# A change to a kernel

A Trainium2 kernel in raw Bass. Each change is traced through the code before it is run; then its result is given, and at the end why.

## The inputs

The reference program's inputs, by name, type and shape:

~~~text
L0_attn_x: float32 [4, 512, 256]
L0_attn_Wq: float32 [256, 2048]
L0_attn_bq: float32 [2048]
L0_attn_Wk: float32 [256, 2048]
L0_attn_bk: float32 [2048]
L0_attn_Wv: float32 [256, 2048]
L0_attn_bv: float32 [2048]
L0_attn_Wo: float32 [2048, 256]
L0_attn_bo: float32 [256]
L0_ffn_w_router: float32 [256, 8]
L0_ffn_w_fc: float32 [8, 256, 256]
L0_ffn_w_proj: float32 [8, 256, 256]
L1_attn_w_qkv: float32 [256, 768]
L1_attn_w_out: float32 [256, 256]
L1_ffn_gate_w: float32 [256, 16]
L1_ffn_w1: float32 [16, 256, 176]
L1_ffn_w3: float32 [16, 256, 176]
L1_ffn_w2: float32 [16, 176, 256]
~~~

## The kernel

This version passes the check below. Parts that the changes do not touch are left out, as marked.

~~~python
from contextlib import ExitStack
import numpy as np
import concourse.bass as bass
from concourse import mybir
F32 = mybir.dt.float32
F32R = mybir.dt.float32r
BF16 = mybir.dt.bfloat16
I32 = mybir.dt.int32
ALU = mybir.AluOpType
ACT = mybir.ActivationFunctionType
AX = mybir.AxisListType
P = 128
BATCH, SEQ, DM = 4, 512, 256
TOKENS = BATCH * SEQ
TILES = TOKENS // P
BT = SEQ // P
# ... lines 17 to 19 left out
TRI = [P * i * (i + 1) // 2 for i in range(BT)]
CAUSAL = P * BT * (BT + 1) // 2
KEY_AT = [sum((BT - j) * P for j in range(k)) for k in range(BT)]
# ... lines 23 to 29 left out
class Memory:
# ... lines 31 to 34 left out
    def pair(self, name, shape):
# ... lines 36 to 40 left out
def both(pair, *index):
    return tuple(t[index] for t in pair)
def constants_phase(nc, x_dram, x_loaded, x_sb, ident, ident_bf, causal_bf):
    with ExitStack() as ctx:
# ... lines 45 to 48 left out
        def _(sp):
            for b in range(BATCH):
                sp.dma_start(x_sb[:, b * BT:(b + 1) * BT, :],
# ... lines 52 to 66 left out
LN_CHAIN = 2 * TILES + BATCH
def layernorm_phase(nc, tag, signals, call, x_sb, ident, xnT, xn_all=None, loads=None, x_loaded=None):
    with ExitStack() as ctx:
# ... lines 70 to 78 left out
        else:
            places = BATCH
            xn = xn_all[:, :, :].rearrange("p (b t) d -> p b t d", b=BATCH)
        turned = [m.ps(f"turned{i}") for i in range(4)]
        chain, var_ready, std_ready, scale_ready, xn_ready, turned_ready, high_ready, low_ready = signals
        chained, batches, turns = call * LN_CHAIN, call * BATCH, call * DK * BATCH
# ... lines 85 to 90 left out
        def _(dve):
            count = [chained]
            def statistics(b):
# ... lines 94 to 96 left out
                for t in tiles:
                    dve.bn_stats(stats[:, t, :], x_sb[:, t, :]).then_inc(chain, 1)
# ... lines 99 to 105 left out
                dve.tensor_scalar(std[:, cols], moments[:, cols, 1], LN_EPS, None, ALU.add).then_inc(var_ready, 1)
# ... lines 107 to 129 left out
            for b in range(1, BATCH):
                low_parts(b)
        @block.scalar
        def _(act):
# ... lines 134 to 137 left out
            def normalize(b):
# ... lines 139 to 141 left out
                for t in range(BT):
                    i = b * BT + t
                    last = act.activation(xn[:, b % places, t, :], x_sb[:, i, :], ACT.Identity, bias=offset[:, i:i + 1],
# ... lines 145 to 159 left out
            for b in range(1, BATCH):
                high_parts(b)
        @block.tensor
        def _(pe):
            for n in range(DK * BATCH):
# ... lines 165 to 173 left out
PAIRS = H0 // 2
UNITS = 2 * BATCH
CH = H0 * DH0 // P
QTOK = SEQ // CH
SCALE0 = float(np.float32(1.0) / np.sqrt(np.float32(DH0)))
# ... lines 179 to 208 stand in the diff
                n += 1
                s += job[0] != "O"
            numbered[slot, part] = rows
    return numbered
NUMBERED = {last: job_numbers(last) for last in (False, True)}
def index_of(kind, *where):
    return next(n for rows in NUMBERED[False].values() for job, n, _ in rows if job == (kind, *where))
class Attention0Loads:
# ... lines 217 to 226 left out
    def pair_weights(self, sp, Wk, Wv, Wo, p):
        for i, w in enumerate((Wk, Wv)):
            sp.dma_start(self.w_raw[:, i, :, :], w.rearrange("(k p) n -> p k n", p=P)[:, :, bass.ds(p * 2 * DH0, 2 * DH0)]).then_inc(self.weights_loaded, 16)
        sp.dma_start(self.w_raw[:, 2, :, :], Wo.rearrange("(h p) n -> p h n", p=P)[:, bass.ds(p * 2, 2), :]).then_inc(self.weights_loaded, 16)
# ... lines 231 to 238 left out
def attention0_phase(nc, loads, x_sb, xnT, ident, ident_bf, causal_bf, Wk, Wv, Wo):
    with ExitStack() as ctx:
        m = Memory(nc, ctx, "a0")
        wq = m.pair("wq", [P, DK, H0 * DH0])
        w_raw, bias_rows, bo_all, probs = loads.w_raw, loads.bias_rows, loads.bo_all, loads.probs
        wk = m.pair("wk", [P, DK, 2 * DH0])
        wv = m.pair("wv", [P, DK, 2 * DH0])
        wo = m.pair("wo", [P, 2, DM])
        bias_all = m.sb("bias_all", [P, 3, H0])
        bias_pair = m.sb("bias_pair", [P, 2, 2])
        qT = m.pair("qT", [P, BATCH * 2 * SEQ])
        kT = [m.pair(f"kT{i}", [P, 2 * SEQ]) for i in range(2)]
        vv = [m.pair(f"v{i}", [P, BT * 2 * DH0]) for i in range(2)]
        pT = m.pair("pT", [P, CAUSAL])
        oT = m.pair("oT", [P, 2, SEQ])
# ... lines 254 to 267 left out
        wk_split, wv_split, wo_split = m.sem("wk_split"), m.sem("wv_split"), m.sem("wo_split")
        bk_staged, bv_staged = m.sem("bk_staged"), m.sem("bv_staged")
        proj_ready, proj_high, proj_read = m.sem("proj_ready"), m.sem("proj_high"), m.sem("proj_read")
# ... lines 271 to 273 left out
        out_ready, out_high, out_read = m.sem("out_ready"), m.sem("out_high"), m.sem("out_read")
        SCORE_TILES = [[(0, 0), (2, P)], [(1, 0)], [(3, 0)]]
        STAT = {0: 0, 2: 1, 1: 2, 3: 3}
        STATS_OF_BANK = [(0, 2), (2, 3), (3, 4)]
# ... lines 278 to 284 stand in the diff
            return proj_bank[n % 2]
        assert len(PROLOGUE_JOBS) % 2 == 0 and STEP_JOBS % 2 == 0
        @block.sync
        def _(sp):
            with sp.Fori(1, PAIRS) as p:
# ... lines 290 to 292 left out
        def _(pool):
            def split_weights(i, pair, count, done):
                raw = w_raw[:, i, :, :].rearrange("p a n -> p (a n)")
                pool.tensor_tensor(pair[0][:, :, :].rearrange("p a n -> p (a n)"), raw, ones[:, 0:1].to_broadcast([P, 4 * DH0]),
                                   ALU.mult).then_inc(raw_high, 1)
                pool.wait_ge(raw_high, count + 1)
                pool.tensor_tensor(pair[1][:, :, :], w_raw[:, i, :, :], f32(pair[0][:, :, :]), ALU.subtract).then_inc(done, 1)
            def normalize(p, u):
                pool.wait_ge(inverse_ready, UNITS * p + u + 1)
                for i in range(BT):
                    rows = probs[u % 2][:, TRI[i]:TRI[i] + (i + 1) * P]
                    by = inverse[:, u % 2, STAT[i]:STAT[i] + 1]
                    if i == 0:
                        last = pool.tensor_tensor(rows, rows, by.to_broadcast([P, P]), ALU.mult)
                    else:
                        last = pool.tensor_scalar(rows, rows, by, 1.0, ALU.mult, ALU.mult)
# ... lines 309 to 315 stand in the diff
                        break
                    normalize(p, u)
                    if last:
                        continue
                    if u == 4:
# ... lines 321 to 327 stand in the diff
            pool.wait_ge(ones_ready, 1)
            pool.wait_ge(weights_loaded, 16 * 3)
            split_weights(0, wk, 0, wk_split)
            split_weights(1, wv, 1, wv_split)
            pool.wait_ge(bias_loaded, 16 * 4)
            pool.tensor_tensor(x_sb[:, :, :], x_sb[:, :, :], bo_all[:, :].rearrange("p (a d) -> p a d", a=1).to_broadcast([P, TILES, DM]),
                               ALU.add).then_inc(bo_added, 1)
            normalize(0, 0)
            step(0, False)
            with pool.Fori(1, PAIRS - 1) as p:
                step(p, False)
            step(PAIRS - 1, True)
        @block.tensor
        def _(pe):
            def project(job, p, n, p_of_data):
                kind, a, b = job
                bank = bank_of(n)
                if kind == "K":
                    for k in range(DK):
                        last = split_matmul(pe, bank[:, :], both(wk, slice(None), k, slice(b * DH0, (b + 1) * DH0)),
                                            both(xnT, slice(None), k, slice(a * SEQ, (a + 1) * SEQ)), k == 0, k == DK - 1)
                elif kind == "V":
                    for t in (2 * b, 2 * b + 1):
                        at = a * SEQ + t * P
                        for k in range(DK):
                            last = split_matmul(pe, bank[:, t % 2 * 256:t % 2 * 256 + 256],
                                                both(xnT, slice(None), k, slice(at, at + P)),
                                                both(wv, slice(None), k), k == 0, k == DK - 1)
                elif kind == "Q":
                    for c in (2 * a, 2 * a + 1):
                        for k in range(DK):
                            tokens = tuple(x[:, k, :].rearrange("p (b t) -> p b t", b=BATCH)[:, :, bass.ds(p_of_data * 2 * QTOK, 2 * QTOK)] for x in xnT)
                            out = bank[:, c % 2 * 256:c % 2 * 256 + 256].rearrange("p (b t) -> p b t", b=BATCH)
                            last = split_matmul(pe, out, both(wq, slice(None), k, slice(c * P, (c + 1) * P)),
                                                tokens, k == 0, k == DK - 1)
                else:
                    for t in (2 * b, 2 * b + 1):
                        for j in range(2):
                            last = split_matmul(pe, bank[:, t % 2 * 256:t % 2 * 256 + 256],
                                                both(oT, slice(None), j, slice(t * P, (t + 1) * P)),
                                                both(wo, slice(None), j), j == 0, j == 1)
# ... lines 369 to 374 stand in the diff
                b, j = divmod(u % UNITS, 2)
                for i, col in SCORE_TILES[bank]:
                    out = score_bank[bank][:, col:col + (i + 1) * P]
# ... lines 378 to 394 left out
            def slot(p, u, last=False):
                g = UNITS * p + u
                score = not (last and u == UNITS)
                pe.wait_ge(probs_ready, g)
                pe.wait_ge(turn_read, 3 * g - 3)
                turn(u - 1, 0)
# ... lines 401 to 407 stand in the diff
                    scores(u, 0)
                turn(u - 1, 1)
                if score:
                    pe.wait_ge(exp_done, 3 * g - 1)
                    scores(u, 1)
                    pe.wait_ge(exp_done, 3 * g)
# ... lines 414 to 420 stand in the diff
                jobs(p, u, 0, last)
                pe.wait_ge(turn_read, 3 * g - 1)
                weigh(u - 1, 1)
                jobs(p, u, 1, last)
                pe.wait_ge(turn_read, 3 * g)
                weigh(u - 1, 2)
# ... lines 427 to 443 stand in the diff
            pe.wait_ge(wk_split, 1)
            for n, job in enumerate(PROLOGUE_JOBS):
                if job[0] == "V":
                    pe.wait_ge(wv_split, 1)
                if job[0] == "Q":
                    pe.wait_ge(wq_split, 2 * job[1] * P // SEQ + 1)
                if n >= 2:
                    pe.wait_ge(proj_read, n - 1)
                project(job, 0, n, 0)
                if n == len(PROLOGUE_JOBS) - 3:
                    pe.wait_ge(proj_read, n + 1)
                    for bank in range(3):
                        scores(0, bank)
            step(0)
# ... lines 458 to 463 stand in the diff
            if kind == "K":
                return [(both(kT[a % 2], slice(None), slice(b * SEQ, (b + 1) * SEQ)), bank[:, :], bias_pair[:, 0, b:b + 1])]
            if kind == "V":
                return [(both(vv[a % 2], slice(None), slice(b * 512, (b + 1) * 512)), bank[:, :], None)]
            pieces = []
            for c in (2 * a, 2 * a + 1):
                out = tuple(x[:, :].rearrange("p (t c) -> p t c", c=CH)[:, :, c] for x in qT)
                pieces.append((out, bank[:, c % 2 * 256:c % 2 * 256 + 256], bias_all[:, 0, c:c + 1]))
            return pieces
        @block.scalar
        def _(act):
            def high(p, job, n, s):
                act.wait_ge(proj_ready, n_of(p, n) + 1)
                for out, src, bias in evacuation(job, n):
                    last = act.copy(out[0], src) if bias is None else act.activation(out[0], src, ACT.Identity, bias=bias)
                last.then_inc(proj_high, 1)
            def n_of(p, n):
# ... lines 481 to 487 stand in the diff
                for i, col in SCORE_TILES[bank]:
                    c = STAT[i]
                    last = act.activation(probs[u % 2][:, TRI[i]:TRI[i] + (i + 1) * P], score_bank[bank][:, col:col + (i + 1) * P],
                                          ACT.Exp, bias=shift[:, u % 2, c:c + 1], scale=SCALE0, accum_out=total[:, u % 2, c:c + 1])
                last.then_inc(exp_done, 1)
            def turned(p, u, group):
                g = UNITS * p + u
                act.wait_ge(turn_ready, 3 * g - 2 + group)
                at = KEY_AT[TURN_TILES[group][0]]
                width = sum((BT - k) * P for k in TURN_TILES[group])
                act.copy(pT[0][:, at:at + width], turn_bank[group % 2][:, 0:width]).then_inc(turn_high, 1)
            def slot(p, u, last=False):
                g = UNITS * p + u
                score = not (last and u == UNITS)
# ... lines 502 to 505 left out
                    exps(p, u, 1)
                turned(p, u, 2)
                if score:
# ... lines 509 to 522 stand in the diff
            act.wait_ge(bk_staged, 1)
            for n, job in enumerate(PROLOGUE_JOBS):
                if n < len(wq_loaded):
# ... lines 526 to 528 left out
                high(None, job, n, n)
                if n == len(PROLOGUE_JOBS) - 3:
# ... lines 531 to 533 left out
            with act.Fori(1, PAIRS - 1) as p:
                step(p)
            step(PAIRS - 1, True)
        @block.vector
        def _(dve):
            def low(p, job, n, s):
                dve.wait_ge(proj_high, (s if p is None else split_at(p, s)) + 1)
                for out, src, bias in evacuation(job, n):
                    if bias is None:
                        last = dve.tensor_tensor(out[1], src, f32(out[0]), ALU.subtract)
                    else:
                        last = dve.scalar_tensor_tensor(out[1], src, bias, f32(out[0]), ALU.add, ALU.subtract)
# ... lines 546 to 559 stand in the diff
                for i, col in SCORE_TILES[bank]:
                    c = STAT[i]
                    last = dve.reduce_max(peak[:, u % 2, c:c + 1], score_bank[bank][:, col:col + (i + 1) * P], AX.X)
# ... lines 563 to 566 left out
            def invert(p, u):
                g = UNITS * p + u
                dve.wait_ge(exp_done, 3 * g + 3)
                dve.reciprocal(inverse[:, u % 2, :], total[:, u % 2, :]).then_inc(inverse_ready, 1)
            def turned(p, u, group):
                g = UNITS * p + u
                dve.wait_ge(turn_high, 3 * g - 2 + group)
                at = KEY_AT[TURN_TILES[group][0]]
                width = sum((BT - k) * P for k in TURN_TILES[group])
                dve.tensor_tensor(pT[1][:, at:at + width], turn_bank[group % 2][:, 0:width],
                                  f32(pT[0][:, at:at + width]), ALU.subtract).then_inc(turn_read, 1)
            def slot(p, u, last=False):
                g = UNITS * p + u
                score = not (last and u == UNITS)
                turned(p, u, 0)
                if score:
                    peak_of(p, u, 0)
                turned(p, u, 1)
                if score:
# ... lines 586 to 591 stand in the diff
                    jobs(p, u, part, last)
                dve.wait_ge(out_high, g)
                j = (u - 1) % 2
# ... lines 595 to 604 stand in the diff
                        dve.wait_ge(bk_staged, p + 2)
                    slot(p, u, last)
            dve.wait_ge(bias_turned, 1)
            dve.tensor_copy(bias_all[:, :, :], turn_bank[0][:, 0:3 * H0]).then_inc(bias_done, 1)
            dve.wait_ge(bias_done, 1)
            dve.tensor_copy(bias_pair[:, 0, :], bias_all[:, 1, 0:2]).then_inc(bk_staged, 1)
            dve.wait_ge(bk_staged, 1)
            for n, job in enumerate(PROLOGUE_JOBS):
# ... lines 613 to 616 left out
                low(None, job, n, n)
                if n == len(PROLOGUE_JOBS) - 3:
                    for bank in range(3):
                        peak_of(0, 0, bank)
                    invert(0, 0)
            dve.wait_ge(bo_added, 1)
            step(0)
# ... lines 624 to 629 stand in the diff
def moe0_phase(nc, x_sb, xnT, ident, w_router, w_fc, w_proj):
    with ExitStack() as ctx:
        m = Memory(nc, ctx, "m0")
        router_raw = m.sb("router_raw", [P, DK, E0])
        router = m.pair("router", [P, DK, E0])
# ... lines 635 to 646 left out
        fc = [m.pair(f"fc{i}", [P, DK, DF0]) for i in range(2)]
        proj = [m.pair(f"proj{i}", [P, FK0, DM]) for i in range(2)]
        relu = m.sb("relu", [P, 2, SEQ])
        square = m.sb("square", [P, 2, SEQ])
        hT = [m.pair(f"hT{i}", [P, FK0, SEQ]) for i in range(2)]
# ... lines 652 to 668 left out
        def _(sp):
            sp.dma_start(router_raw[:, :, :], w_router.rearrange("(k p) e -> p k e", p=P)).then_inc(router_loaded, 16)
            def load(e, i, done):
                if not isinstance(done, int) or done > 0:
                    sp.wait_ge(split_done[i], done)
                for j, w in enumerate((w_fc, w_proj)):
                    src = w.rearrange("e (k p) n -> p e k n", p=P)[:, bass.ds(e, 1), :, :]
# ... lines 676 to 682 left out
        def _(pool):
# ... lines 684 to 687 left out
            def split_weights(i, p, count):
                pool.wait_ge(raw_loaded[i], 32 * (p + 1))
                for j, pair in enumerate((fc[i], proj[i])):
                    raw = w_raw[i][:, j, :]
                    high, low = (t[:, :, :].rearrange("p k n -> p (k n)") for t in pair)
                    pool.tensor_tensor(high, raw, ones[:, 0:1].to_broadcast([P, 2 * DM]), ALU.mult).then_inc(raw_high, 1)
                    pool.wait_ge(raw_high, 2 * count + j + 2)
                    last = pool.tensor_tensor(low, raw, f32(high), ALU.subtract)
                last.then_inc(split_done[i], 1)
            def step(p, last=False):
                for c in range(PER_STEP):
# ... lines 699 to 703 left out
                    if c == 1 and not (isinstance(p, int) and p == 0):
# ... lines 705 to 716 left out
        def _(pe):
# ... lines 718 to 728 left out
            def up(p, c):
                n = PER_STEP * p + c
                for i in range(FK0):
                    at = 2 * (c % 2) + i
                    if not isinstance(n, int) or n >= 2:
# ... lines 734 to 739 left out
            def down(p, c):
                n = PER_STEP * p + c
                pe.wait_ge(low_ready, FK0 * (n + 1))
                for half in range(2):
                    if not isinstance(n, int) or n >= 2:
                        pe.wait_ge(down_read, 2 * (n - 2) + half + 1)
                    elif n == 0:
                        pe.wait_ge(combine_ready, 1)
                    for t in (2 * half, 2 * half + 1):
                        for i in range(FK0):
                            last = split_matmul(pe, down_bank[2 * (c % 2) + half][:, t % 2 * DM:(t % 2 + 1) * DM],
# ... lines 751 to 753 left out
            def step(p):
                for c in range(PER_STEP):
# ... lines 756 to 760 left out
                    elif not isinstance(p, int) or p > 0:
# ... lines 762 to 767 left out
        def _(act):
# ... lines 769 to 775 left out
            def chunk(p, c):
                n = PER_STEP * p + c
                for i in range(FK0):
                    act.wait_ge(up_ready, FK0 * n + i + 1)
                    if not isinstance(n, int) or n >= 1:
                        act.wait_ge(square_ready, FK0 * (n - 1) + i + 1)
                    act.activation(relu[:, i, :], up_bank[2 * (c % 2) + i][:, :], ACT.Relu).then_inc(relu_ready, 1)
                for i in range(FK0):
                    act.wait_ge(square_ready, FK0 * n + i + 1)
                    if not isinstance(n, int) or n >= 2:
# ... lines 786 to 794 left out
        def _(dve):
# ... lines 796 to 818 left out
            mine(dve.tensor_scalar(share[:, 1, :], gap[:, :], 1.0, None, ALU.add))
# ... lines 820 to 824 left out
            dve.tensor_tensor(combine[:, :, :], hits[0], hits[1], ALU.add).then_inc(combine_ready, 1)
            def squares(p, c):
                n = PER_STEP * p + c
                for i in range(FK0):
                    dve.wait_ge(relu_ready, FK0 * n + i + 1)
                    if not isinstance(n, int) or n >= 1:
                        dve.wait_ge(low_ready, FK0 * (n - 1) + i + 1)
                    dve.tensor_tensor(square[:, i, :], up_bank[2 * (c % 2) + i][:, :], relu[:, i, :], ALU.mult).then_inc(square_ready, 1)
            def outputs(p, c):
                n = PER_STEP * p + c
                e = 2 * p + c // CHUNKS
                for half in range(2):
                    dve.wait_ge(down_ready, 2 * n + half + 1)
                    for t in (2 * half, 2 * half + 1):
                        tile = c % CHUNKS * BT + t
                        last = dve.scalar_tensor_tensor(x_sb[:, tile, :], down_bank[2 * (c % 2) + half][:, t % 2 * DM:(t % 2 + 1) * DM],
                                                        combine[:, tile, bass.ds(e, 1)], x_sb[:, tile, :], ALU.mult, ALU.add)
                    last.then_inc(down_read, 1)
            def step(p):
                for c in range(PER_STEP):
# ... lines 845 to 847 left out
                    elif not isinstance(p, int) or p > 0:
# ... lines 849 to 855 left out
HALF = P // DH1
HALVES = 2 * BATCH
# ... lines 858 to 866 left out
class Stacks:
# ... lines 868 to 873 left out
    def load(self, queue, s, loaded):
        for which, stack in enumerate((self.qs, self.ks)):
            for row, product in enumerate(PRODUCTS):
                src = self.parts_dram[which, product[which]].rearrange("b (f h d) t -> d (b f) h t", f=2, d=DH1)
                out = stack[row * DH1:(row + 1) * DH1, bass.ds((s % 2) * (HALF * SEQ), HALF * SEQ)]
                queue.dma_start(out.rearrange("p (a h t) -> p a h t", a=1, h=HALF), src[:, bass.ds(s, 1), :, :]).then_inc(loaded, 16)
STACK_DMAS = 2 * len(PRODUCTS)
def project1_phase(nc, loads, stacks, xnT, parts_dram, values):
    with ExitStack() as ctx:
        m = Memory(nc, ctx, "p1")
        raw, raw_loaded = loads.w_qkv, loads.qkv_loaded
        w = m.pair("w", [P, DK, 3 * DM])
        parts = m.sb("parts", [P, 4, 3, SEQ], BF16)
# ... lines 887 to 889 left out
        proj_ready, first, rest_ready, second, third = (m.sem(n) for n in ("proj_ready", "first", "rest_ready", "second", "third"))
# ... lines 891 to 894 left out
        QK = [(which, half) for half in range(2) for which in range(2)]
        @block.sync
        def _(sp):
            for n in range(4 * BATCH):
                b, (which, half) = n // 4, QK[n % 4]
                sp.wait_ge(third, n + 1)
                sp.wait_ge(second, n + 1)
                sp.dma_start(parts_dram[which, :, b, half * P:(half + 1) * P, :].rearrange("s r t -> r s t"),
                             parts[:, n % 4, :, :]).then_inc(stored[n % 4], 16)
            for i in range(4):
                sp.wait_ge(stored[i], 16 * BATCH)
# ... lines 906 to 910 left out
        def _(pe):
            pe.wait_ge(w_split, 1)
            for b in range(BATCH):
                for j in range(2):
# ... lines 915 to 921 left out
                    last.then_inc(proj_ready, 1)
                for j, (which, half) in enumerate(QK):
                    if b:
                        pe.wait_ge(rest_ready, 4 * (b - 1) + j + 1)
                    at = which * DM + half * P
# ... lines 927 to 929 left out
                    last.then_inc(proj_ready, 1)
        @block.scalar
        def _(act):
            def second_part(n):
                act.wait_ge(rest_ready, n + 1)
                act.copy(parts[:, n % 4, 1, :], rest[:, n % 3, :]).then_inc(second, 1)
            act.wait_ge(raw_loaded, 16)
            act.copy(w[0][:, :, :], raw[:, :, :]).then_inc(w_high, 1)
            for b in range(BATCH):
                for j in range(2):
                    act.wait_ge(proj_ready, PER_BATCH * b + j + 1)
                    for t in range(2):
                        out = values[:, 2 * b:2 * b + 2, 2 * j + t, :]
                        last = act.copy(out, bank[j][:, t * DM:(t + 1) * DM].rearrange("p (h d) -> p h d", h=2))
                    last.then_inc(values_read, 1)
                for j in range(4):
                    n = 4 * b + j
                    act.wait_ge(proj_ready, PER_BATCH * b + 2 + j + 1)
                    if n >= 4:
                        act.wait_ge(stored[n % 4], 16 * (n // 4))
                    act.copy(parts[:, n % 4, 0, :], bank[2 + j][:, :]).then_inc(first, 1)
                    if n:
                        second_part(n - 1)
            second_part(4 * BATCH - 1)
        @block.vector
        def _(dve):
            dve.wait_ge(w_high, 1)
            dve.tensor_tensor(w[1][:, :, :], raw[:, :, :], f32(w[0][:, :, :]), ALU.subtract).then_inc(w_split, 1)
            def third_part(n):
                dve.wait_ge(second, n + 1)
                dve.tensor_tensor(parts[:, n % 4, 2, :], rest[:, n % 3, :], parts[:, n % 4, 1, :], ALU.subtract).then_inc(third, 1)
            for n in range(4 * BATCH):
# ... lines 962 to 964 left out
                dve.tensor_tensor(rest[:, n % 3, :], bank[2 + n % 4][:, :], parts[:, n % 4, 0, :], ALU.subtract).then_inc(rest_ready, 1)
                if n:
                    third_part(n - 1)
            third_part(4 * BATCH - 1)
def attention1_phase(nc, loads, stacks, x_sb, values, ident, ident_bf, causal_bf):
    with ExitStack() as ctx:
# ... lines 971 to 975 left out
        w_pair = m.pair("w", [P, 2, DM])
        probs = [m.sb(f"probs{i}", [P, CAUSAL]) for i in range(4)]
        pT = [m.pair(f"pT{i}", [P, CAUSAL]) for i in range(2)]
        oT = m.pair("oT", [P, SEQ])
# ... lines 980 to 993 left out
        out_high, out_read = m.sem("out_high"), m.sem("out_read")
        proj_ready, proj_read = m.sem("proj_ready"), m.sem("proj_read")
# ... lines 996 to 1008 left out
        def _(pool):
            for t in placed:
                pool.memset(t[:, :].bitcast(F32), 0.0).then_inc(zeroed, 1)
            def normalize(s, u):
                pool.wait_ge(inverse_ready, HALF * s + u + 1)
                for i in range(BT):
                    rows = probs[u % 4][:, TRI[i]:TRI[i] + (i + 1) * P]
                    by = inverse[:, u % 2, STAT[i]:STAT[i] + 1]
                    if i == 0:
                        last = pool.tensor_tensor(rows, rows, by.to_broadcast([P, P]), ALU.mult)
                    else:
                        last = pool.tensor_scalar(rows, rows, by, 1.0, ALU.mult, ALU.mult)
# ... lines 1021 to 1025 left out
        def _(pe):
            def scores(s, u, bank):
                at = ((s + u // HALF) % 2) * (HALF * SEQ) + u % HALF * SEQ
                for i, col in SCORE_TILES[bank]:
                    out = score_bank[bank][:, col:col + (i + 1) * P]
                    pe.matmul(out, qs[:, bass.ds(at + i * P, P)], ks[:, bass.ds(at, (i + 1) * P)], start=True, stop=False)
# ... lines 1032 to 1046 left out
            def project(s, j):
                for t in (2 * j, 2 * j + 1):
                    last = split_matmul(pe, proj_bank[:, t % 2 * DM:(t % 2 + 1) * DM], both(oT, slice(None), slice(t * P, (t + 1) * P)),
                                        tuple(x[:, bass.ds(s % 2, 1), :].rearrange("p a d -> p (a d)") for x in w_pair), True, True)
                last.then_inc(proj_ready, 1)
            def slot(s, w, last=False):
# ... lines 1053 to 1055 left out
                first = isinstance(s, int) and s == 0
# ... lines 1057 to 1067 left out
                if w == 0 and not first:
                    pe.wait_ge(out_read, s)
                    project(s - 1, 0)
                if w == 1 and not first:
                    pe.wait_ge(proj_read, 2 * s - 1)
                    project(s - 1, 1)
# ... lines 1074 to 1076 left out
                for k in range(BT):
                    done = weigh(w, k)
                done.then_inc(weighed, 1)
# ... lines 1080 to 1091 left out
            for w in range(HALF):
                slot(0, w)
            with pe.Fori(1, HALVES - 1) as s:
                for w in range(HALF):
                    slot(s, w)
            for w in range(HALF):
                slot(HALVES - 1, w, last=True)
            pe.wait_ge(out_read, HALVES)
            project(HALVES - 1, 0)
            pe.wait_ge(proj_read, 2 * HALVES - 1)
            project(HALVES - 1, 1)
        @block.scalar
        def _(act):
# ... lines 1105 to 1119 left out
            def slot(s, w, last=False):
# ... lines 1121 to 1154 left out
        def _(dve):
            def place(s, half, count):
                heads = slice(half * HALF // 2, (half + 1) * HALF // 2)
                src = values[:, bass.ds(s, 1), :, :].rearrange("p a k (h d) -> p h (a k) d", h=HALF)[:, heads]
                high, low = (t[:, :].rearrange("p (h g) -> p h g", h=HALF)[:, heads, 0:BT * P].rearrange("p h (k c) -> p h k c", k=BT)[:, :, :, 0:DH1] for t in placed)
                dve.tensor_scalar(high, src, 1.0, None, ALU.mult).then_inc(placed_high, 1)
                dve.wait_ge(placed_high, count + 1)
                dve.tensor_tensor(low, src, f32(high), ALU.subtract).then_inc(values_placed, 1)
# ... lines 1163 to 1182 left out
            def add_projected(s, j):
                dve.wait_ge(proj_ready, 2 * s + j + 1)
                rows = x_sb[:, bass.ds(s // 2 * BT + 2 * j, 2), :].rearrange("p t d -> p (t d)")
                dve.tensor_tensor(rows, proj_bank[:, :], rows, ALU.add).then_inc(proj_read, 1)
            def slot(s, w, last=False):
# ... lines 1188 to 1211 left out
                if w == HALF - 1:
                    dve.wait_ge(out_high, s + 1)
                    dve.tensor_tensor(oT[1][:, :], out_bank[:, :], f32(oT[0][:, :]), ALU.subtract).then_inc(out_read, 1)
# ... lines 1215 to 1271 left out
def route1_phase(nc, loads, xnT, ident, slot_of, share, experts_of):
    with ExitStack() as ctx:
# ... lines 1274 to 1276 left out
        before = m.sb("before", [P, P], BF16)
# ... lines 1278 to 1349 left out
        def _(dve):
# ... lines 1351 to 1387 left out
            dve.tensor_tensor(hits_bf[:, :], hit[:, 0, :], hit[:, 1, :], ALU.add).then_inc(hits_ready, 1)
# ... lines 1389 to 1413 left out
def experts1_phase(nc, xn, slot_of, experts_of, rows_dram, outs_dram, rows_zeroed, w13, w2, w13_loaded, w2_loaded, ident):
    with ExitStack() as ctx:
        m = Memory(nc, ctx, "e1")
        rows = m.sb("rows", [P, RING1, DM])
# ... lines 1418 to 1463 left out
        def _(sp):
            def load(q, r):
# ... lines 1466 to 1468 left out
                sp.dma_start(rows[:, r % RING1, :], rows_dram[bass.ds(s * P, P), :]).then_inc(loaded[r % RING1], 16)
            def tile_step(q, r):
# ... lines 1471 to 1473 left out
                if exists(s - 2):
                    sp.wait_ge(out_ready, s - 1)
                    sp.dma_start(outs_dram[bass.ds((s - 2) * P, P), :], outs[:, (r - 2) % RING1, :]).then_inc(stored[(r - 2) % RING1], 16)
# ... lines 1477 to 1529 left out
        def _(act):
            for (high, low), load, count in pieces():
                act.wait_ge(load, count)
                act.copy(high, f32(low)).then_inc(w_high, 1)
# ... lines 1534 to 1557 left out
        def _(dve):
            for n, ((high, low), _, _) in enumerate(pieces()):
                dve.wait_ge(w_high, n + 1)
                dve.tensor_tensor(low, f32(low), f32(high), ALU.subtract).then_inc(w_split, 1)
# ... lines 1562 to 1578 left out
def combine1_phase(nc, x_sb, slot_of, share, outs_dram, out_dram):
    with ExitStack() as ctx:
        m = Memory(nc, ctx, "c1")
        picked = m.sb("picked", [P, 2, TILES, DM])
        gathered = [m.sem(f"gathered{b}") for b in range(BATCH)]
# ... lines 1584 to 1586 left out
        def _(pool):
            for t in range(TILES):
                for j in range(2):
                    pool.indirect_dma_start(picked[:, j, t, :], None, outs_dram[:, :],
                                            bass.IndirectOffsetOnAxis(ap=slot_of[:, j, t:t + 1], axis=0)).then_inc(gathered[t // BT], 16)
        @block.vector
        def _(dve):
            for b in range(BATCH):
                dve.wait_ge(gathered[b], 16 * 2 * BT)
                for j in range(2):
                    if j:
                        dve.wait_ge(first_added, BT * (b + 1))
                    for t in range(b * BT, (b + 1) * BT):
                        dve.scalar_tensor_tensor(x_sb[:, t, :], picked[:, j, t, :], share[:, j, t:t + 1], x_sb[:, t, :],
                                                 ALU.mult, ALU.add).then_inc(added if j else first_added, 1)
        @block.sync
        def _(sp):
            for b in range(BATCH):
                sp.wait_ge(added, BT * (b + 1))
                sp.dma_start(out_dram[b].rearrange("(t p) d -> p t d", p=P), x_sb[:, b * BT:(b + 1) * BT, :]).then_inc(stored, 16)
            sp.wait_ge(stored, 16 * BATCH)
def two_layers(nc, x, Wq, bq, Wk, bk, Wv, bv, Wo, bo, w_router, w_fc, w_proj, w_qkv, w_out, gate_w, w1, w3, w2, out):
    with ExitStack() as ctx:
        m = Memory(nc, ctx, "all")
        x_sb = m.sb("x", [P, TILES, DM])
# ... lines 1612 to 1622 left out
        x_loaded = [m.sem(f"x_loaded{b}") for b in range(BATCH)]
# ... lines 1624 to 1635 left out
        with ExitStack() as layer:
            l1 = Memory(nc, layer, "l1")
            values = l1.sb("values", [P, HALVES, BT, P])
# ... lines 1639 to 1661 left out
def kernel(**inputs):
# ... lines 1663 to 1668 left out
    for name in _INS:
        a = _np.ascontiguousarray(inputs[name])
        arrays[f"in_{name}_dram"] = a
        args.append(nc.dram_tensor(f"in_{name}_dram", a.shape, _mybir.dt.from_np(a.dtype), kind="ExternalInput").ap())
    for i, (shape, dtype) in enumerate(_OUTS):
        dt = _mybir.dt.from_np(_np.dtype(dtype))
        args.append(nc.dram_tensor(f"out_{i}_dram", shape, dt, kind="ExternalOutput").ap())
# ... lines 1676 to 1679 left out
~~~

## The check

Each version is built for the chip and then run in the instruction-level simulator with its race detector on. The run must end, and the outputs must be finite and agree with the reference within bounds. A version can fail by a data race, a semaphore race, a deadlock, NaN or inf, wrong values, a read of memory that it has not written, or a refusal by the build. The simulator fills memory that was never written with NaN and refuses most reads of bytes that still belong to an earlier tile. The race detector takes semaphore waits and drains, with what follows from them, as order. Queue order serves between TensorE's matmuls and transposes, except in the row-tile case below; on another engine it does not order a compute instruction's write after an earlier compute instruction's read, whatever the distance. It also counts as data races, when nothing orders them, two engines on one PSUM bank and 32-partition quadrant, reads included; two matmuls from different row tiles of one tiling mode into one bank and quadrant; and two Pool instructions in which different Q7 cores both read or both write the same 16 partitions, the cores being counted from each operand's start partition. A wait on an engine's compute instruction covers its earlier compute instructions. Most reads of SBUF or PSUM bytes last written under another tensor's name are refused, padding included.

## Change 1, to the kernel above

~~~diff
--- before.py
+++ after.py
@@ -179,30 +179,34 @@
 def step_jobs(last):
     jobs = {}
     for slot in range(1, UNITS + 1):
-        batch = (slot // 2 + 1) % BATCH
-        if last and slot >= UNITS - 2:
-            parts = [[], [], [], []]
-        elif slot % 2 == 0:
-            parts = [[], [("K", batch, 0)], [], [("K", batch, 1)]]
-        elif slot < UNITS - 1:
-            parts = [[], [("V", batch, 0)], [], [("V", batch, 1)]]
+        if slot % 2 == 0:
+            keys, values = (slot // 2 + 1) % BATCH, slot // 2 % BATCH
+            make_keys, make_values = not (last and slot >= UNITS - 2), not (last and slot == UNITS)
+            jobs[slot] = [[("V", values, 1)] * make_values, [("K", keys, 0)] * make_keys, [], [("K", keys, 1)] * make_keys]
         else:
-            q = [("Q", c, None) for c in range(CH // 2)]
-            parts = [q[:2], q[2:5], q[5:], [("V", batch, 0), ("V", batch, 1)]]
-        pair = (slot - 2) // 2
-        parts.append([] if slot % 2 else [("O", pair, 0), ("O", pair, 1)])
-        jobs[slot] = parts
+            done = (slot - 3) // 2 % BATCH
+            output = [("O", done, 0), ("O", done, 1)]
+            values = [("V", (slot // 2 + 1) % BATCH, 0)]
+            if slot < UNITS - 1:
+                jobs[slot] = [output, values, [], []]
+            elif last:
+                jobs[slot] = [output, [], [], []]
+            else:
+                q = [("Q", c, None) for c in range(CH // 2)]
+                jobs[slot] = [output, q[:3], q[3:6], q[6:] + values]
     return jobs
 JOBS = {last: step_jobs(last) for last in (False, True)}
 PROLOGUE_JOBS = [("K", 0, 0), ("K", 0, 1), ("V", 0, 0), ("V", 0, 1)] + \
     [("Q", c, None) for c in range(CH // 2)] + [("K", 1, 0), ("K", 1, 1)]
 STEP_JOBS = sum(len(part) for parts in JOBS[False].values() for part in parts)
-STEP_SPLIT_JOBS = sum(len(part) for parts in JOBS[False].values() for part in parts[:4])
+LAST_JOBS = sum(len(part) for parts in JOBS[True].values() for part in parts)
+STEP_SPLIT_JOBS = sum(job[0] != "O" for parts in JOBS[False].values() for part in parts for job in part)
+LATE_JOBS = 2
 def job_numbers(last):
     n = s = 0
     numbered = {}
     for slot in range(1, UNITS + 1):
-        for part in range(5):
+        for part in range(BT):
             rows = []
             for job in JOBS[last][slot][part]:
                 rows.append((job, n, s))
@@ -278,7 +282,7 @@
         TURN_TILES = [[0], [1], [2, 3]]
         block = ctx.enter_context(nc.Block())
         def job_at(p, n):
-            return len(PROLOGUE_JOBS) + STEP_JOBS * p + n
+            return len(PROLOGUE_JOBS) - LATE_JOBS + STEP_JOBS * p + n
         def split_at(p, n):
             return len(PROLOGUE_JOBS) + STEP_SPLIT_JOBS * p + n
         def bank_of(n):
@@ -309,7 +313,7 @@
                 last.then_inc(probs_ready, 1)
             def step(p, last):
                 if not isinstance(p, int) or p > 0:
-                    pool.wait_ge(proj_ready, job_at(p, 0))
+                    pool.wait_ge(proj_ready, job_at(p, LATE_JOBS))
                 split_weights(2, wo, 3 * p + 2, wo_split)
                 for u in range(1, UNITS + 1):
                     if u == UNITS and last:
@@ -321,7 +325,7 @@
                         pool.wait_ge(weights_loaded, 16 * 3 * (p + 2))
                         pool.wait_ge(proj_ready, job_at(p, index_of("K", 3, 1)) + 1)
                         split_weights(0, wk, 3 * p + 3, wk_split)
-                    if u == 5:
+                    if u == 6:
                         pool.wait_ge(proj_ready, job_at(p, index_of("V", 3, 1)) + 1)
                         split_weights(1, wv, 3 * p + 4, wv_split)
             pool.memset(ones[:, :], 1.0).then_inc(ones_ready, 1)
@@ -369,6 +373,10 @@
                 last.then_inc(proj_ready, 1)
             def jobs(p, slot, part, last):
                 for job, n, _ in NUMBERED[last][slot, part]:
+                    if isinstance(p, int) and p == 0 and n < LATE_JOBS:
+                        continue
+                    if slot == UNITS - 1 and job[0] == "V":
+                        pe.wait_ge(wv_split, p + 2)
                     pe.wait_ge(proj_read, job_at(p, n) - 1)
                     project(job, p, n, p + 1)
             def scores(u, bank):
@@ -401,7 +409,7 @@
                 if score:
                     pe.wait_ge(exp_done, 3 * g - 2)
                     if u == 2:
-                        pe.wait_ge(proj_read, job_at(p, 0))
+                        pe.wait_ge(proj_read, job_at(p, LATE_JOBS))
                     elif u % 2 == 0:
                         made = index_of("Q", CH // 2 - 1, None) if u == UNITS else index_of("K", u // 2, 1)
                         pe.wait_ge(proj_read, job_at(p, made) + 1)
@@ -414,7 +422,9 @@
                     scores(u, 2)
                 pe.wait_ge(turn_read, 3 * g - 2)
                 pe.wait_ge(out_read, g - 1)
-                if u % 2 and u > 1:
+                if u == 1:
+                    pe.wait_ge(proj_read, job_at(p, 0))
+                elif u % 2:
                     pe.wait_ge(proj_read, job_at(p, index_of("V", u // 2, 1)) + 1)
                 weigh(u - 1, 0)
                 turn(u - 1, 2)
@@ -427,17 +437,12 @@
                 jobs(p, u, 2, last)
                 weigh(u - 1, 3).then_inc(out_ready, 1)
                 jobs(p, u, 3, last)
-                if u % 2 == 0:
-                    pe.wait_ge(out_read, g)
-                    jobs(p, u, 4, last)
             def step(p, last=False):
                 for u in range(1, UNITS + 1):
-                    if u == 2:
+                    if u == 3:
                         pe.wait_ge(wo_split, p + 1)
                     if u == UNITS - 2 and not last:
                         pe.wait_ge(wk_split, p + 2)
-                    if u == UNITS - 1 and not last:
-                        pe.wait_ge(wv_split, p + 2)
                     slot(p, u, last)
             pe.wait_ge(bias_loaded, 16 * 4)
             pe.transpose(turn_bank[0][:, 0:3 * H0], bias_rows[:, :], ident[0:3 * H0, 0:3 * H0]).then_inc(bias_turned, 1)
@@ -458,6 +463,10 @@
             with pe.Fori(1, PAIRS - 1) as p:
                 step(p)
             step(PAIRS - 1, True)
+            pe.wait_ge(out_read, UNITS * PAIRS)
+            for half in range(2):
+                pe.wait_ge(proj_read, job_at(PAIRS - 1, LAST_JOBS + half) - 1)
+                project(("O", BATCH - 1, half), PAIRS - 1, LAST_JOBS + half, None)
         def evacuation(job, n):
             kind, a, b = job
             bank = bank_of(n)
@@ -481,7 +490,8 @@
                 return n if p is None else job_at(p, n)
             def jobs(p, slot, part, last):
                 for job, n, s in NUMBERED[last][slot, part]:
-                    high(p, job, n, s)
+                    if job[0] != "O":
+                        high(p, job, n, s)
             def exps(p, u, bank):
                 g = UNITS * p + u
                 act.wait_ge(shift_ready, 3 * g + bank + 1)
@@ -509,14 +519,14 @@
                     exps(p, u, 2)
                 for part in range(3):
                     jobs(p, u, part, last)
+                if u == 1:
+                    act.wait_ge(bv_staged, p + 1)
                 act.wait_ge(out_ready, g)
                 j = (u - 1) % 2
                 act.activation(oT[0][:, j, :], out_bank[:, :], ACT.Identity, bias=bias_pair[:, 1, j:j + 1]).then_inc(out_high, 1)
                 jobs(p, u, 3, last)
             def step(p, last=False):
                 for u in range(1, UNITS + 1):
-                    if u == 1:
-                        act.wait_ge(bv_staged, p + 1)
                     if u == UNITS - 2 and not last:
                         act.wait_ge(bk_staged, p + 2)
                     slot(p, u, last)
@@ -546,14 +556,18 @@
                 last.then_inc(proj_read, 1)
             def jobs(p, slot, part, last):
                 for job, n, s in NUMBERED[last][slot, part]:
-                    if job[0] != "O":
+                    if isinstance(p, int) and p == 0 and n < LATE_JOBS:
+                        continue
+                    if job[0] == "O":
+                        add_output(p, job, n)
+                    else:
                         low(p, job, n, s)
-                        continue
-                    _, b, half = job
-                    dve.wait_ge(proj_ready, job_at(p, n) + 1)
-                    t = b * BT + 2 * half
-                    rows = x_sb[:, t:t + 2, :].rearrange("p t d -> p (t d)")
-                    dve.tensor_tensor(rows, bank_of(n)[:, :], rows, ALU.add).then_inc(proj_read, 1)
+            def add_output(p, job, n):
+                _, b, half = job
+                dve.wait_ge(proj_ready, job_at(p, n) + 1)
+                t = b * BT + 2 * half
+                rows = x_sb[:, t:t + 2, :].rearrange("p t d -> p (t d)")
+                dve.tensor_tensor(rows, bank_of(n)[:, :], rows, ALU.add).then_inc(proj_read, 1)
             def peak_of(p, u, bank):
                 g = UNITS * p + u
                 dve.wait_ge(scores_ready, 3 * g + bank + 1)
@@ -586,6 +600,9 @@
                     peak_of(p, u, 1)
                     peak_of(p, u, 2)
                 turned(p, u, 2)
+                if u == 1:
+                    dve.tensor_copy(bias_pair[:, 1, :], bias_all[:, 2, bass.ds(p * 2, 2)]).then_inc(bv_staged, 1)
+                    dve.wait_ge(bv_staged, p + 1)
                 if score:
                     invert(p, u)
                 for part in range(3):
@@ -595,10 +612,7 @@
                 dve.scalar_tensor_tensor(oT[1][:, j, :], out_bank[:, :], bias_pair[:, 1, j:j + 1], f32(oT[0][:, j, :]),
                                          ALU.add, ALU.subtract).then_inc(out_read, 1)
                 jobs(p, u, 3, last)
-                jobs(p, u, 4, last)
             def step(p, last=False):
-                dve.tensor_copy(bias_pair[:, 1, :], bias_all[:, 2, bass.ds(p * 2, 2)]).then_inc(bv_staged, 1)
-                dve.wait_ge(bv_staged, p + 1)
                 for u in range(1, UNITS + 1):
                     if u == UNITS - 2 and not last:
                         dve.tensor_copy(bias_pair[:, 0, :], bias_all[:, 1, bass.ds(p * 2 + 2, 2)]).then_inc(bk_staged, 1)
@@ -624,6 +638,8 @@
             with dve.Fori(1, PAIRS - 1) as p:
                 step(p)
             step(PAIRS - 1, True)
+            for half in range(2):
+                add_output(PAIRS - 1, ("O", BATCH - 1, half), LAST_JOBS + half)
 E0, DF0 = 8, 256
 FK0 = DF0 // P
 CHUNKS = BATCH
~~~

### Trace

**1. Hunks in order.**
- `step_jobs`: O jobs move from part 4 of an even slot to part 0 of the next odd slot. V halves are spread over an odd and an even slot. Parts fall from 5 to 4.
- `LAST_JOBS`, `LATE_JOBS = 2`: new counts; the formula of `STEP_SPLIT_JOBS` is rewritten. `job_at` shifts by -2.
- Pool: the `wo` split waits for `job_at(p, LATE_JOBS)`; the `wv` split moves from u=5 to u=6.
- PE: skips n<2 at p=0. `wv_split` is waited inside `jobs`, `wo_split` at u=3, and there are new `proj_read` waits at u=1 and u=2. The part 4 block with its `out_read` wait goes, and two O jobs are added at the end.
- ACT: skips O; the `bv_staged` wait moves into slot 1.
- DVE: `add_output` is factored out, the `bias_pair[:, 1, :]` copy moves to slot 1 after `turned(p, u, 2)`, and two O adds are added at the end.

**2. Numbering.** `CH // 2` is 8: the Q output view needs BATCH·2·QTOK = 256, so QTOK=32 and CH=16. PAIRS is 8.
A full step numbers as follows.
- Slot 1: O3 n0, n1; V(1,0) n2.
- Slot 2: V(1,1) n3; K2 n4, n5.
- Slot 3: O0 n6, n7; V(2,0) n8.
- Slot 4: V(2,1) n9; K3 n10, n11.
- Slot 5: O1 n12, n13; V(3,0) n14.
- Slot 6: V(3,1) n15; K0 n16, n17.
- Slot 7: O2 n18, n19; Q n20–27; V(0,0) n28.
- Slot 8: V(0,1) n29; K1 n30, n31.

That makes 32 jobs, 24 of them split. The last step is identical through n15, then O2 is n16 and n17, so LAST_JOBS=18.
`index_of` reads the False table, and the last step uses it only for K(2,1) n5, K(3,1) n11, V(1,1) n3, V(2,1) n9 and V(3,1) n15, which agree.

**3. Do the semaphore counts stay continuous when p=0 drops two jobs?** The prologue has 14 jobs. `job_at(0, 2)` = 12+2 = 14, the next index. `job_at(1, 0)` = 44 = 14 + 30 jobs done in step 0. `split_at(1, 0)` = 38 = 14+24. The skipped jobs are O, so s is untouched. Bank parity is kept, since 12 and 32 are even. PE and DVE both carry the skip, and ACT skips every O. The counts match.

**4. O reads `oT` a slot later; is it complete, and can it be overwritten early?** In slot 3 of p=0, g=3, and PE has passed `pe.wait_ge(out_read, g - 1)`, which is 2, before `weigh(u - 1, 0)` and so before part 0. Count 2 means DVE's low half of slot 2 is written, itself after `out_high`. ACT next writes `oT[0][:, 0, :]` in slot 3 after `out_ready` 3, raised by `weigh(u - 1, 3)`, issued after both O jobs. The Trainium skill's page on TensorE says matmuls complete in program order, so that wait covers the O reads. The removed wait `out_read, g` is thus replaced.

**5. Can `wo` change under O3 of the preceding pair?** Pool waits `proj_ready` ≥ `job_at(p, 2)`: at p=1 that is 46, which includes indices 44 and 45, the two late O jobs. PE's first O with the new weights is n6 in slot 3, after `wo_split` p+1.
Could this be a cycle? Pool normalized unit 8p before entering step p, so slot 1's `probs_ready` is met; O3 needs nothing later from Pool. Slot 2 needs `normalize(p, 1)`, which follows the split. No cycle. Pool's own rewrite of `wo[0]` after its earlier read goes through `wo_split`, PE and `proj_ready`.

**6. `wv`.** Pool at u=6 waits `V(3, 1)`+1, n15, in slot 6 part 0, the last job using the current weights. PE runs that without `normalize(p, 6)`. The next pair's V(0,0) waits `wv_split` p+2 in slot 7 part 3; V(0,1) follows in slot 8. The load was awaited at u=4. The SP waits of lines 290–292 are left out; the order of splits wo, wk, wv and the counts 3p+2..3p+4 stay the same.

**7. `vv` by batch parity.** V(1,0) lands in `vv[1]` in slot 1, last read in slot 8 of the preceding pair, earlier on PE than that projection. V(1,1) lands in slot 2, while slots 1 and 2 weigh `vv[0]`. V(2,0) in slot 3 overwrites `vv[0]` after slot 2. V(0,0) in slot 7 overwrites `vv[0]`, last read in slot 6.
The readers: slot 3 waits for n3, slot 5 for n9, slot 7 for n15. Slot 1 waits `proj_read` ≥ `job_at(p, 0)`, which includes n29 of the previous step; at p=0 it is 12, already awaited in the prologue. All are raised by DVE before it needs slot 1's weigh.

**8. `kT` and `qT`.** Slot 2 waits for 14+32p; K(1,1) is index 11+32p. The two extra are O adds that DVE does in slot 1, so no stall results. Q jobs start in part 1 of slot 7, after all three `scores` of unit 7. Slot 8 scores wait for n27+1; DVE reads it in slot 7 part 3.

**9. `bias_pair[:, 1, :]` is rewritten by DVE after DVE itself read it in slot 8.** Queue order does not order a write after an earlier read there. That read raises `out_read`; PE waits `out_read` g-1 in slot 1, then issues `turn(u - 1, 2)`; ACT waits its `turn_ready`, raises `turn_high`, and DVE waits for that in `turned(p, u, 2)`, directly before the copy. The chain closes. ACT's slot 8 read was covered by `out_high`. Slot 1 readers wait `bv_staged` p+1 on both engines, and DVE raises it before any wait on ACT's output evacuation, so no cycle forms.

**10. `bias_pair[:, 0, :]` at u=6 against DVE's K(3,1) read (n11).** The removed part 4 jobs used to help order this. Now n13 in slot 5 waits `proj_read` ≥ `job_at(p, 13) - 1`, which covers n11, and DVE's `add_output` of n13 waits on its `proj_ready`. That precedes slot 6, so the order holds.

**11. Projection banks and part order.** Each job waits for the read of the job two before. O banks are read by DVE alone; split banks by ACT, then DVE through `proj_high`. PE issues parts 0–2 before `out_ready`; ACT drains parts 0–2 before waiting for it, DVE before waiting for `out_high`, and part 3 follows on all three. In slot 7 part 3 the `wv_split` wait depends only on slot 6 work.

**12. Tail.** Slot 8 of p=7 has g=64 = `UNITS * PAIRS`. Indices 254 and 255 use banks 0 and 1; the first waits `proj_read` 253, so index 252 is read. DVE adds both to tiles 12–15. `wo` still holds pair 7, as Pool has no further split. Operands are the same forms as before, and no buffer grows.

**13. Forecast.** No fault was found. The riskiest new access is the DVE copy into `bias_pair[:, 1, :]` in slot 1, closed by `pe.wait_ge(out_read, g - 1)` leading through `turn(u - 1, 2)` to the `turn_high` wait. The delayed O read of `oT` is closed by the same PE wait. The version should pass; the remaining doubt is the left-out SP lines.

Verdict before the run: it passes the check (chance of passing: 90 in 100).

### Result

The version passed the check.

## Why change 1 passed

A near version failed with a data race:

~~~text
RaceCondition: Single-core race (core 0)
WRITE(a0_bias_pair) without proper synchronization with prior op READ(a0_bias_pair) which is DVE instruction #223, but this WRITE is only synchronized with DVE instructions through #221.
[cut]
~~~

From that version to this one:

~~~diff
--- before.py
+++ after.py
@@ -200,4 +200,5 @@
     [("Q", c, None) for c in range(CH // 2)] + [("K", 1, 0), ("K", 1, 1)]
 STEP_JOBS = sum(len(part) for parts in JOBS[False].values() for part in parts)
+LAST_JOBS = sum(len(part) for parts in JOBS[True].values() for part in parts)
 STEP_SPLIT_JOBS = sum(job[0] != "O" for parts in JOBS[False].values() for part in parts for job in part)
 LATE_JOBS = 2
@@ -465,6 +466,6 @@
             pe.wait_ge(out_read, UNITS * PAIRS)
             for half in range(2):
-                pe.wait_ge(proj_read, job_at(PAIRS, half) - 1)
-                project(("O", BATCH - 1, half), PAIRS, half, None)
+                pe.wait_ge(proj_read, job_at(PAIRS - 1, LAST_JOBS + half) - 1)
+                project(("O", BATCH - 1, half), PAIRS - 1, LAST_JOBS + half, None)
         def evacuation(job, n):
             kind, a, b = job
@@ -519,4 +520,6 @@
                 for part in range(3):
                     jobs(p, u, part, last)
+                if u == 1:
+                    act.wait_ge(bv_staged, p + 1)
                 act.wait_ge(out_ready, g)
                 j = (u - 1) % 2
@@ -525,6 +528,4 @@
             def step(p, last=False):
                 for u in range(1, UNITS + 1):
-                    if u == 1:
-                        act.wait_ge(bv_staged, p + 1)
                     if u == UNITS - 2 and not last:
                         act.wait_ge(bk_staged, p + 2)
@@ -600,4 +601,7 @@
                     peak_of(p, u, 2)
                 turned(p, u, 2)
+                if u == 1:
+                    dve.tensor_copy(bias_pair[:, 1, :], bias_all[:, 2, bass.ds(p * 2, 2)]).then_inc(bv_staged, 1)
+                    dve.wait_ge(bv_staged, p + 1)
                 if score:
                     invert(p, u)
@@ -610,6 +614,4 @@
                 jobs(p, u, 3, last)
             def step(p, last=False):
-                dve.tensor_copy(bias_pair[:, 1, :], bias_all[:, 2, bass.ds(p * 2, 2)]).then_inc(bv_staged, 1)
-                dve.wait_ge(bv_staged, p + 1)
                 for u in range(1, UNITS + 1):
                     if u == UNITS - 2 and not last:
@@ -638,5 +640,5 @@
             step(PAIRS - 1, True)
             for half in range(2):
-                add_output(PAIRS, ("O", BATCH - 1, half), half)
+                add_output(PAIRS - 1, ("O", BATCH - 1, half), LAST_JOBS + half)
 E0, DF0 = 8, 256
 FK0 = DF0 // P
~~~

The riskiest spot is DVE's rewrite of `bias_pair[:, 1, :]` once per pair. DVE last reads that memory in slot 8, in the `scalar_tensor_tensor` that raises `out_read`. The check states the deciding rule: outside TensorE, queue order does not order a compute instruction's write after an earlier compute instruction's read.

The near version put the copy at the head of `step`. By then part 3 of slot 8 had made DVE wait only on K work, which PE issues without waiting for that `out_read`. The message names a `WRITE(a0_bias_pair)` after DVE's read #223, synchronized only through #221; the read is likely this one.

In the passing kernel before the change, `pe.wait_ge(out_read, g)` ahead of part 4, followed by DVE's `proj_ready` wait for those O jobs, gave the order. The change removes that block.

Here the copy follows `turned(p, u, 2)`. In slot 1, `pe.wait_ge(out_read, g - 1)` asks for 8p, which covers slot 8; then come `turn(u - 1, 2)`, ACT's `turn_high` and DVE's wait for 3g. ACT's own earlier read is covered by `out_high`. Its `bv_staged` wait had to move too: left at the head of `step`, ACT would never supply the `turn_high` that DVE needs (not run).

On a chip. No chip run of this version is shown, and a pass in the simulator leaves that open.

The trace in hindsight. Step 9 decided it: it names the DVE rewrite, the slot 8 read and the chain from `out_read` to `turn_high`, the very order the near version lacked.

Step 8 is false for the first pair: "K(1,1) is index 11+32p" and "the two extra are O adds". At p=0 the prologue's K(1,1) has index 13 and no O adds ran; the wait for 14 covers all 14 prologue jobs. The formula holds from p=1, and the conclusion stands. Step 1 also calls the `proj_read` wait at u=2 new; it stood before the change, and its value, 14+32p, is the same.

Recounted and sound: 32 jobs with 24 split, 18 in the last step, 44 and 38 at p=1, the tail indices 254 and 255. Step 6 left the SP lines open; the pass settles that doubt for the simulator only.

To carry over. When a change removes or moves a block whose waits also ordered a same-engine rewrite of a small staging buffer, find the last read on each engine and trace a semaphore chain from it to the rewrite; then check that waits moved with the rewrite form no cycle.
